# First version of the whole DLRM tower kernel: gathers, three cross layers and the dense tower, as five hand-synchronised engine programs

A Trainium2 kernel in raw Bass, reviewed for correctness before it was run.

## The reference

~~~python
import numpy as np
import jax
import jax.numpy as jnp
def _softmax(x, axis=-1):
    return jax.nn.softmax(x, axis=axis)
def _gelu(x):
    return jax.nn.gelu(x, approximate=True)
def _silu(x):
    return jax.nn.silu(x)
def _sigmoid(x):
    return jax.nn.sigmoid(x)
def _layernorm(x, axis=-1, eps=1e-05):
    m = jnp.mean(x, axis=axis, keepdims=True)
    v = jnp.var(x, axis=axis, keepdims=True)
    return (x - m) / jnp.sqrt(v + eps)
def _scatter_add(tgt, idx, src, axis=0):
    return tgt.at[idx].add(src)
def _segment_sum(src, seg, n):
    return jax.ops.segment_sum(src, seg, n)
kernel_name = 'mk_dlrm_tower_d1_rec_r8_269da2'
def setup_inputs(seed: int=0):
    np.random.seed(seed)
    _w = jnp.asarray
    def _rec_inputs():
        import jax
        import jax.numpy as jnp
        _tk = jax.random.key(seed)
        dense_ctx = jax.random.normal(jax.random.fold_in(_tk, 190), (512, 16), jnp.float32)
        ids = jnp.stack([jax.random.randint(jax.random.fold_in(_tk, 200 + f), (512,), 0, v, jnp.int32) for f, v in enumerate([12500, 125000, 125000, 125000, 1250, 12500, 12500, 12500, 1250, 125000, 1000, 1250, 1250, 12500, 12500, 1250, 12500, 1000, 1000, 125000, 1250, 12500, 12500, 12500, 1250, 12500, 1000, 1000, 1000, 12500, 1000, 1250, 1250, 125000, 1000, 1000, 1250, 125000, 1250])], axis=1)
        tbl_0 = 0.05 * jax.random.normal(jax.random.fold_in(_tk, 500 + 0), (12500, 16), jnp.float32)
        tbl_1 = 0.05 * jax.random.normal(jax.random.fold_in(_tk, 500 + 1), (125000, 16), jnp.float32)
        tbl_2 = 0.05 * jax.random.normal(jax.random.fold_in(_tk, 500 + 2), (125000, 16), jnp.float32)
        tbl_3 = 0.05 * jax.random.normal(jax.random.fold_in(_tk, 500 + 3), (125000, 16), jnp.float32)
        tbl_4 = 0.05 * jax.random.normal(jax.random.fold_in(_tk, 500 + 4), (1250, 16), jnp.float32)
        tbl_5 = 0.05 * jax.random.normal(jax.random.fold_in(_tk, 500 + 5), (12500, 16), jnp.float32)
        tbl_6 = 0.05 * jax.random.normal(jax.random.fold_in(_tk, 500 + 6), (12500, 16), jnp.float32)
        tbl_7 = 0.05 * jax.random.normal(jax.random.fold_in(_tk, 500 + 7), (12500, 16), jnp.float32)
        tbl_8 = 0.05 * jax.random.normal(jax.random.fold_in(_tk, 500 + 8), (1250, 16), jnp.float32)
        tbl_9 = 0.05 * jax.random.normal(jax.random.fold_in(_tk, 500 + 9), (125000, 16), jnp.float32)
        tbl_10 = 0.05 * jax.random.normal(jax.random.fold_in(_tk, 500 + 10), (1000, 16), jnp.float32)
        tbl_11 = 0.05 * jax.random.normal(jax.random.fold_in(_tk, 500 + 11), (1250, 16), jnp.float32)
        tbl_12 = 0.05 * jax.random.normal(jax.random.fold_in(_tk, 500 + 12), (1250, 16), jnp.float32)
        tbl_13 = 0.05 * jax.random.normal(jax.random.fold_in(_tk, 500 + 13), (12500, 16), jnp.float32)
        tbl_14 = 0.05 * jax.random.normal(jax.random.fold_in(_tk, 500 + 14), (12500, 16), jnp.float32)
        tbl_15 = 0.05 * jax.random.normal(jax.random.fold_in(_tk, 500 + 15), (1250, 16), jnp.float32)
        tbl_16 = 0.05 * jax.random.normal(jax.random.fold_in(_tk, 500 + 16), (12500, 16), jnp.float32)
        tbl_17 = 0.05 * jax.random.normal(jax.random.fold_in(_tk, 500 + 17), (1000, 16), jnp.float32)
        tbl_18 = 0.05 * jax.random.normal(jax.random.fold_in(_tk, 500 + 18), (1000, 16), jnp.float32)
        tbl_19 = 0.05 * jax.random.normal(jax.random.fold_in(_tk, 500 + 19), (125000, 16), jnp.float32)
        tbl_20 = 0.05 * jax.random.normal(jax.random.fold_in(_tk, 500 + 20), (1250, 16), jnp.float32)
        tbl_21 = 0.05 * jax.random.normal(jax.random.fold_in(_tk, 500 + 21), (12500, 16), jnp.float32)
        tbl_22 = 0.05 * jax.random.normal(jax.random.fold_in(_tk, 500 + 22), (12500, 16), jnp.float32)
        tbl_23 = 0.05 * jax.random.normal(jax.random.fold_in(_tk, 500 + 23), (12500, 16), jnp.float32)
        tbl_24 = 0.05 * jax.random.normal(jax.random.fold_in(_tk, 500 + 24), (1250, 16), jnp.float32)
        tbl_25 = 0.05 * jax.random.normal(jax.random.fold_in(_tk, 500 + 25), (12500, 16), jnp.float32)
        tbl_26 = 0.05 * jax.random.normal(jax.random.fold_in(_tk, 500 + 26), (1000, 16), jnp.float32)
        tbl_27 = 0.05 * jax.random.normal(jax.random.fold_in(_tk, 500 + 27), (1000, 16), jnp.float32)
        tbl_28 = 0.05 * jax.random.normal(jax.random.fold_in(_tk, 500 + 28), (1000, 16), jnp.float32)
        tbl_29 = 0.05 * jax.random.normal(jax.random.fold_in(_tk, 500 + 29), (12500, 16), jnp.float32)
        tbl_30 = 0.05 * jax.random.normal(jax.random.fold_in(_tk, 500 + 30), (1000, 16), jnp.float32)
        tbl_31 = 0.05 * jax.random.normal(jax.random.fold_in(_tk, 500 + 31), (1250, 16), jnp.float32)
        tbl_32 = 0.05 * jax.random.normal(jax.random.fold_in(_tk, 500 + 32), (1250, 16), jnp.float32)
        tbl_33 = 0.05 * jax.random.normal(jax.random.fold_in(_tk, 500 + 33), (125000, 16), jnp.float32)
        tbl_34 = 0.05 * jax.random.normal(jax.random.fold_in(_tk, 500 + 34), (1000, 16), jnp.float32)
        tbl_35 = 0.05 * jax.random.normal(jax.random.fold_in(_tk, 500 + 35), (1000, 16), jnp.float32)
        tbl_36 = 0.05 * jax.random.normal(jax.random.fold_in(_tk, 500 + 36), (1250, 16), jnp.float32)
        tbl_37 = 0.05 * jax.random.normal(jax.random.fold_in(_tk, 500 + 37), (125000, 16), jnp.float32)
        tbl_38 = 0.05 * jax.random.normal(jax.random.fold_in(_tk, 500 + 38), (1250, 16), jnp.float32)
        _rk = jax.random.fold_in(_tk, 7)
        W_top1 = 0.05 * jax.random.normal(jax.random.fold_in(_tk, 801), (400, 512), jnp.float32)
        W_top2 = 0.0441942 * jax.random.normal(jax.random.fold_in(_tk, 802), (512, 256), jnp.float32)
        W_top3 = 0.0625 * jax.random.normal(jax.random.fold_in(_tk, 803), (256, 1), jnp.float32)
        b_top1 = jnp.zeros((512,), jnp.float32)
        b_top2 = jnp.zeros((256,), jnp.float32)
        return (dense_ctx, ids, tbl_0, tbl_1, tbl_2, tbl_3, tbl_4, tbl_5, tbl_6, tbl_7, tbl_8, tbl_9, tbl_10, tbl_11, tbl_12, tbl_13, tbl_14, tbl_15, tbl_16, tbl_17, tbl_18, tbl_19, tbl_20, tbl_21, tbl_22, tbl_23, tbl_24, tbl_25, tbl_26, tbl_27, tbl_28, tbl_29, tbl_30, tbl_31, tbl_32, tbl_33, tbl_34, tbl_35, tbl_36, tbl_37, tbl_38, W_top1, b_top1, W_top2, b_top2, W_top3)
    dense_ctx, ids, tbl_0, tbl_1, tbl_2, tbl_3, tbl_4, tbl_5, tbl_6, tbl_7, tbl_8, tbl_9, tbl_10, tbl_11, tbl_12, tbl_13, tbl_14, tbl_15, tbl_16, tbl_17, tbl_18, tbl_19, tbl_20, tbl_21, tbl_22, tbl_23, tbl_24, tbl_25, tbl_26, tbl_27, tbl_28, tbl_29, tbl_30, tbl_31, tbl_32, tbl_33, tbl_34, tbl_35, tbl_36, tbl_37, tbl_38, W_top1, b_top1, W_top2, b_top2, W_top3 = _rec_inputs()
    def _L0_rec_setup():
        import jax, jax.numpy as jnp
        import numpy as np
        B, F0, D = (256, 39, 16)
        CROSS = [128, 128, 128]
        key = jax.random.key(seed)
        k0, k1, k2, k3 = jax.random.split(key, 4)
        inputs = jax.random.normal(k0, (B, F0, D), dtype=jnp.float32)
        f0 = jax.random.normal(k1, (F0 * F0, CROSS[0]), dtype=jnp.float32) * 0.05
        f1 = jax.random.normal(k2, (CROSS[0] * F0, CROSS[1]), dtype=jnp.float32) * 0.05
        f2 = jax.random.normal(k3, (CROSS[1] * F0, CROSS[2]), dtype=jnp.float32) * 0.05
        return {'inputs': inputs, 'f0': f0, 'f1': f1, 'f2': f2}
    _L0_rec_all = _L0_rec_setup()
    _L0_rec_in = {k: v for k, v in _L0_rec_all.items() if k in ('f0', 'f1', 'f2')}
    del _L0_rec_all
    return {'dense_ctx': dense_ctx, 'ids': ids, 'tbl_0': tbl_0, 'tbl_1': tbl_1, 'tbl_2': tbl_2, 'tbl_3': tbl_3, 'tbl_4': tbl_4, 'tbl_5': tbl_5, 'tbl_6': tbl_6, 'tbl_7': tbl_7, 'tbl_8': tbl_8, 'tbl_9': tbl_9, 'tbl_10': tbl_10, 'tbl_11': tbl_11, 'tbl_12': tbl_12, 'tbl_13': tbl_13, 'tbl_14': tbl_14, 'tbl_15': tbl_15, 'tbl_16': tbl_16, 'tbl_17': tbl_17, 'tbl_18': tbl_18, 'tbl_19': tbl_19, 'tbl_20': tbl_20, 'tbl_21': tbl_21, 'tbl_22': tbl_22, 'tbl_23': tbl_23, 'tbl_24': tbl_24, 'tbl_25': tbl_25, 'tbl_26': tbl_26, 'tbl_27': tbl_27, 'tbl_28': tbl_28, 'tbl_29': tbl_29, 'tbl_30': tbl_30, 'tbl_31': tbl_31, 'tbl_32': tbl_32, 'tbl_33': tbl_33, 'tbl_34': tbl_34, 'tbl_35': tbl_35, 'tbl_36': tbl_36, 'tbl_37': tbl_37, 'tbl_38': tbl_38, 'W_top1': W_top1, 'b_top1': b_top1, 'W_top2': W_top2, 'b_top2': b_top2, 'W_top3': W_top3, 'L0_rec_f0': _L0_rec_in['f0'], 'L0_rec_f1': _L0_rec_in['f1'], 'L0_rec_f2': _L0_rec_in['f2']}
def reference(dense_ctx, ids, tbl_0, tbl_1, tbl_2, tbl_3, tbl_4, tbl_5, tbl_6, tbl_7, tbl_8, tbl_9, tbl_10, tbl_11, tbl_12, tbl_13, tbl_14, tbl_15, tbl_16, tbl_17, tbl_18, tbl_19, tbl_20, tbl_21, tbl_22, tbl_23, tbl_24, tbl_25, tbl_26, tbl_27, tbl_28, tbl_29, tbl_30, tbl_31, tbl_32, tbl_33, tbl_34, tbl_35, tbl_36, tbl_37, tbl_38, W_top1, b_top1, W_top2, b_top2, W_top3, L0_rec_f0, L0_rec_f1, L0_rec_f2):
    import jax
    import jax.numpy as jnp
    def _L0_rec_ref(inputs, f0, f1, f2):
        import jax, jax.numpy as jnp
        import numpy as np
        B, F0, D = (256, 39, 16)
        CROSS = [128, 128, 128]
        filters = [f0, f1, f2]
        x0 = inputs
        xk = inputs
        outs = []
        for W in filters:
            b, f, d = x0.shape
            g = xk.shape[1]
            z = jnp.einsum('bfd,bgd->bfgd', x0, xk).reshape(b, f * g, d)
            cur = jnp.einsum('bpd,pm->bmd', z, W)
            outs.append(cur)
            xk = cur
        result = jnp.concatenate(outs, axis=1)
        return jnp.sum(result, axis=-1)
    e = jnp.stack([tbl_0[ids[:, 0]], tbl_1[ids[:, 1]], tbl_2[ids[:, 2]], tbl_3[ids[:, 3]], tbl_4[ids[:, 4]], tbl_5[ids[:, 5]], tbl_6[ids[:, 6]], tbl_7[ids[:, 7]], tbl_8[ids[:, 8]], tbl_9[ids[:, 9]], tbl_10[ids[:, 10]], tbl_11[ids[:, 11]], tbl_12[ids[:, 12]], tbl_13[ids[:, 13]], tbl_14[ids[:, 14]], tbl_15[ids[:, 15]], tbl_16[ids[:, 16]], tbl_17[ids[:, 17]], tbl_18[ids[:, 18]], tbl_19[ids[:, 19]], tbl_20[ids[:, 20]], tbl_21[ids[:, 21]], tbl_22[ids[:, 22]], tbl_23[ids[:, 23]], tbl_24[ids[:, 24]], tbl_25[ids[:, 25]], tbl_26[ids[:, 26]], tbl_27[ids[:, 27]], tbl_28[ids[:, 28]], tbl_29[ids[:, 29]], tbl_30[ids[:, 30]], tbl_31[ids[:, 31]], tbl_32[ids[:, 32]], tbl_33[ids[:, 33]], tbl_34[ids[:, 34]], tbl_35[ids[:, 35]], tbl_36[ids[:, 36]], tbl_37[ids[:, 37]], tbl_38[ids[:, 38]]], axis=1)
    z = _L0_rec_ref(e, L0_rec_f0, L0_rec_f1, L0_rec_f2)
    z = z.reshape(z.shape[0], -1)
    h = jnp.concatenate([z, dense_ctx], axis=1)
    h = jnp.maximum(h @ W_top1 + b_top1, 0.0)
    h = jnp.maximum(h @ W_top2 + b_top2, 0.0)
    y = h @ W_top3
    return y
_drawn_inputs = setup_inputs
def setup_inputs(seed=0):
    import zlib
    import numpy as np
    out = dict(_drawn_inputs(seed))
    spreads = {'b_top1': (0.0, 0.671), 'b_top2': (0.0, 0.301)}
    factors = {'tbl_0': 4.583,
     'tbl_1': 4.976,
     'tbl_2': 5.033,
     'tbl_3': 4.994,
     'tbl_4': 4.666,
     'tbl_5': 5.174,
     'tbl_6': 4.84,
     'tbl_7': 4.661,
     'tbl_8': 4.897,
     'tbl_9': 4.291,
     'tbl_10': 5.447,
     'tbl_11': 4.551,
     'tbl_12': 4.697,
     'tbl_13': 4.578,
     'tbl_14': 4.909,
     'tbl_15': 5.197,
     'tbl_16': 5.602,
     'tbl_17': 4.91,
     'tbl_18': 5.197,
     'tbl_19': 4.785,
     'tbl_20': 4.899,
     'tbl_21': 4.981,
     'tbl_22': 4.548,
     'tbl_23': 4.634,
     'tbl_24': 4.348,
     'tbl_25': 4.385,
     'tbl_26': 4.674,
     'tbl_27': 5.091,
     'tbl_28': 4.852,
     'tbl_29': 4.753,
     'tbl_30': 5.076,
     'tbl_31': 4.392,
     'tbl_32': 4.746,
     'tbl_33': 5.199,
     'tbl_34': 4.915,
     'tbl_35': 4.753,
     'tbl_36': 4.959,
     'tbl_37': 4.94,
     'tbl_38': 5.031,
     'L0_rec_f1': 5.387,
     'L0_rec_f2': 8.0}
    for name, (base, spread) in spreads.items():
        noise = np.random.default_rng([zlib.crc32(name.encode()), seed]).standard_normal(out[name].shape)
        drawn = base * np.exp(spread * noise) if base else spread * noise
        out[name] = jnp.asarray(drawn.astype(out[name].dtype))
    for name, factor in factors.items():
        out[name] = (out[name] * factor).astype(out[name].dtype)
    return out
~~~

## The kernel

A first version; none has passed the check yet.

The kernel handles 512 samples in four chunks of 128: it gathers 39 embeddings per sample and transposes them to a (sample, dim)-by-feature layout. The first cross layer is built from the 780 symmetric products, and the second splits its multiply-accumulate between VectorE and a ScalarE/GpSimd pair. The third layer uses only per-sample Gram blocks, because its output is summed over the embedding dim. Large matmuls use float32r high and low parts to keep near-fp32 accuracy. Preparation of the next group and the previous chunk's tower are interleaved with the current group, and the middle chunks run in a per-engine `Fori`.

~~~python
from contextlib import ExitStack
import concourse.bass as bass
from concourse import mybir
F32 = mybir.dt.float32
F32R = mybir.dt.float32r
I32 = mybir.dt.int32
ALU = mybir.AluOpType
ACT = mybir.ActivationFunctionType
AX_X = mybir.AxisListType.X
P = 128
NF = 39
D = 16
M = 128
NB = 512
NCHUNK = NB // P
GROUPS = 4
TILES = 4
BT = P // D
BG = BT * TILES
COLS = BG * D
TPC = GROUPS * TILES
NK = NF // 2 + 1
KB = 3
ZB = -(-NK // KB)
XW = NF + NK - 1
FB = 4
KIND = "DADADADADD"
NBANK = len(KIND)
SLOTS = TILES * NBANK
WIDTH = [min(FB, NF - FB * j) for j in range(NBANK)]
YB = 4
STT = sum(w for w, k in zip(WIDTH, KIND) if k == "D")
MUL = sum(w for w, k in zip(WIDTH, KIND) if k == "A")
NA = KIND.count("A")
ADDS = NA
PROD0, STEP = 8, 3
TRANS0 = PROD0 + 3
L1_LAG = 5
CUR_SLOT = TRANS0 + STEP * (ZB - 1) + L1_LAG + 1
GRAM = 8
GATHERS = -(-NF // 3)
H1, H2 = 512, 256
N1, N2 = H1 // P, H2 // P
ND = 16
def stt_count(tile, j):
    return tile * STT + sum(w for w, k in zip(WIDTH[:j + 1], KIND) if k == "D")
def mul_count(tile, j):
    return tile * MUL + sum(w for w, k in zip(WIDTH[:j + 1], KIND) if k == "A")
def krows(k):
    return NF * min(KB, NK - KB * k)
def build(nc, dense_ctx, ids, tables, w_top1, b_top1, w_top2, b_top2, w_top3, f0, f1, f2,
          identity, sample_mask, out):
    with ExitStack() as ctx:
        def sb(name, shape, dt=F32):
            return ctx.enter_context(nc.sbuf_tensor(name, shape, dt))
        def psum(name, shape):
            return ctx.enter_context(nc.psum_tensor(name, shape, F32))
        def sem(name):
            return ctx.enter_context(nc.semaphore(name))
        ident = sb("ident", [P, P])
        mask = sb("mask", [P, BT])
        ids_sb = sb("ids_sb", [P, NF], I32)
        xg = sb("xg", [P, NF, D])
        xt = sb("xt", [NF, P * D])
        xs = sb("xs", [P, GROUPS, TILES, XW])
        zp = sb("zp", [P, 3, TILES, KB * NF])
        z_hi = sb("z_hi", [P, 3, COLS], F32R)
        z_lo = sb("z_lo", [P, 3, COLS], F32R)
        wa = sb("wa", [P, ZB, M])
        wb = sb("wb", [P, ZB, M])
        ws = sb("ws", [P, ZB, M])
        ws_hi = sb("ws_hi", [P, ZB, M], F32R)
        ws_lo = sb("ws_lo", [P, ZB, M], F32R)
        w1 = sb("w1", [P, NF * M])
        w1_hi = sb("w1_hi", [P, NF * M], F32R)
        w1_lo = sb("w1_lo", [P, NF * M], F32R)
        w2 = sb("w2", [P, NF, M])
        c_hi = sb("c_hi", [P, 2, COLS], F32R)
        c_lo = sb("c_lo", [P, 2, COLS], F32R)
        scaled = sb("scaled", [P, 2, NA, FB * M])
        psumg = sb("psumg", [P, 2, FB * M])
        part = sb("part", [P, 2, 4, M])
        half = sb("half", [P, 2, 2, M])
        cur2 = sb("cur2", [P, 2, M])
        xd = sb("xd", [P, 2, BT, NF + 1])
        gs = sb("gs", [P, NF + 1, P])
        z1 = sb("z1", [P, P])
        z1m = sb("z1m", [P, P])
        z2m = sb("z2m", [P, P])
        z3m = sb("z3m", [P, P])
        wt1 = sb("wt1", [P, 3, H1])
        wt1d = sb("wt1d", [ND, H1])
        wt2 = sb("wt2", [P, N1, H2])
        wt3 = sb("wt3", [P, N2])
        b1 = sb("b1", [P, N1])
        b2 = sb("b2", [P, N2])
        dn = sb("dn", [P, NCHUNK, ND])
        dnt = sb("dnt", [ND, NB])
        h1s = sb("h1s", [P, N1, P])
        h2s = sb("h2s", [P, N2, P])
        ysb = sb("ysb", [1, NB])
        y_ps = psum("y_ps", [P, YB, FB * M])
        t_ps = psum("t_ps", [P, 2, COLS])
        c_ps = psum("c_ps", [P, COLS])
        m_ps = psum("m_ps", [P, COLS])
        ident_in = sem("ident_in")
        pairs_in = sem("pairs_in")
        pairs_zero = sem("pairs_zero")
        w1_in = sem("w1_in")
        w2_in = sem("w2_in")
        top_in = sem("top_in")
        dense_in = sem("dense_in")
        ids_in = sem("ids_in")
        gathered = sem("gathered")
        ones_set = sem("ones_set")
        ws_sum = sem("ws_sum")
        ws_high = sem("ws_high")
        ws_low = sem("ws_low")
        w1_high = sem("w1_high")
        w1_low = sem("w1_low")
        turned = sem("turned")
        turned_out = sem("turned_out")
        multiplied = sem("multiplied")
        z_turned = sem("z_turned")
        z_high = sem("z_high")
        z_low = sem("z_low")
        l1_step = sem("l1_step")
        c_high = sem("c_high")
        c_low = sem("c_low")
        z1_sum = sem("z1_sum")
        z1_kept = sem("z1_kept")
        y_ready = sem("y_ready")
        stt_done = sem("stt_done")
        mul_done = sem("mul_done")
        add_done = sem("add_done")
        half_done = sem("half_done")
        cur2_ready = sem("cur2_ready")
        xd_ready = sem("xd_ready")
        gram_ready = sem("gram_ready")
        gram_out = sem("gram_out")
        z2_kept = sem("z2_kept")
        tail_ready = sem("tail_ready")
        tail_out = sem("tail_out")
        y_out = sem("y_out")
        def wait(eng, s, n):
            if not isinstance(n, int) or n > 0:
                eng.wait_ge(s, n)
        def turn1_count(chunk, piece):
            return chunk * 8 + 1 + piece + 1
        def turn2_count(chunk, q):
            return chunk * 8 + 5 + q + 1
        ids_rows = ids.rearrange("(c p) f -> c p f", p=P)
        out_rows = out.rearrange("(c b) o -> c (o b)", b=P)
        def pair_loads():
            flat = f0
            for k in range(NK):
                kb, r0 = divmod(k, KB)
                r0 *= NF
                for lo, hi in ((0, NF - k), (NF - k, NF)):
                    if hi <= lo:
                        continue
                    first = lo * NF + (lo + k) % NF
                    a = flat[first:first + (hi - lo - 1) * (NF + 1) + 1:NF + 1, :]
                    yield wa[r0 + lo:r0 + hi, kb, :], a
                    if k:
                        first = ((lo + k) % NF) * NF + lo
                        b = flat[first:first + (hi - lo - 1) * (NF + 1) + 1:NF + 1, :]
                        yield wb[r0 + lo:r0 + hi, kb, :], b
        pair_list = list(pair_loads())
        block = ctx.enter_context(nc.Block())
        @block.sync
        def _(sp):
            def load_ids(chunk):
                sp.dma_start(ids_sb[:], ids_rows[chunk]).then_inc(ids_in, 16)
            def send(chunk):
                sp.wait_ge(tail_out, 4 * chunk + 4)
                sp.dma_start(out_rows[chunk:chunk + 1], ysb[:, chunk * P:(chunk + 1) * P]).then_inc(y_out, 16)
            load_ids(0)
            sp.dma_start(ident[:], identity).then_inc(ident_in, 16)
            sp.dma_start(mask[:], sample_mask).then_inc(ident_in, 16)
            sp.dma_start(w1[:].rearrange("g (f m) -> g f m", m=M),
                         f1.rearrange("(f g) m -> g f m", g=P)).then_inc(w1_in, 16)
            sp.wait_ge(pairs_zero, 1)
            for to, of in pair_list[0::2]:
                sp.dma_start(to, of).then_inc(pairs_in, 16)
            sp.dma_start(w2[:], f2.rearrange("(f g) m -> g f m", g=P)).then_inc(w2_in, 16)
            sp.wait_ge(gathered, 16 * NF)
            load_ids(1)
            for c in range(2, NCHUNK):
                sp.wait_ge(gathered, 16 * NF * c)
                load_ids(c)
                send(c - 2)
            send(NCHUNK - 2)
            send(NCHUNK - 1)
            sp.wait_ge(y_out, 16 * NCHUNK)
        @block.gpsimd
        def _(pool):
            def gather(feats):
                for f in feats:
                    nc.gpsimd.indirect_dma_start(
                        xg[:, f, :], None, tables[f],
                        bass.IndirectOffsetOnAxis(ap=ids_sb[:, f:f + 1], axis=0)).then_inc(gathered, 16)
            nc.gpsimd.memset(wb[:], 0.0).then_inc(pairs_zero, 1)
            pool.wait_ge(ids_in, 16)
            gather(range(NF))
            pool.wait_ge(ident_in, 32)
            for u in range(2):
                nc.gpsimd.tensor_copy(xd[:, u, :, NF], mask[:]).then_inc(ones_set, 1)
            pool.wait_ge(ones_set, 2)
            def chunk(c, first=False, last=False):
                for q in range(GROUPS):
                    for t in range(TILES):
                        tile = c * TPC + q * TILES + t
                        u = t % 2
                        if t == 0:
                            pool.wait_ge(turned_out, turn2_count(c, q))
                        wait(pool, gram_ready, tile - 1)
                        nc.gpsimd.tensor_tensor(
                            xd[:, u, :, 0:NF],
                            mask[:].unsqueeze(2).to_broadcast([P, BT, NF]),
                            xs[:, q, t, 0:NF].unsqueeze(1).to_broadcast([P, BT, NF]),
                            ALU.mult).then_inc(xd_ready, 1)
                        for a in range(1, NA):
                            pool.wait_ge(mul_done, tile * MUL + FB * (a + 1))
                            wait(pool, add_done, tile * ADDS + a - 1)
                            prev = scaled[:, u, 0, :] if a == 1 else psumg[:, (a - 1) % 2, :]
                            nc.gpsimd.tensor_tensor(psumg[:, a % 2, :], prev, scaled[:, u, a, :],
                                                    ALU.add).then_inc(add_done, 1)
                        pool.wait_ge(add_done, tile * ADDS + NA - 1)
                        wait(pool, cur2_ready, tile - 1)
                        if q == 0 and t == 0 and not last:
                            pool.wait_ge(ids_in, 16 * (c + 2))
                            pool.wait_ge(turned, turn1_count(c, 3))
                        g = psumg[:, (NA - 1) % 2, :].rearrange("p (h m) -> p h m", m=2 * M)
                        nc.gpsimd.tensor_tensor(
                            part[:, u, 2:4, :].rearrange("p h m -> p (h m)"),
                            g[:, 0, :], g[:, 1, :], ALU.add).then_inc(add_done, 1)
                        if q < 3 and not last:
                            lo = GATHERS * q + GATHERS * t // TILES
                            hi = GATHERS * q + GATHERS * (t + 1) // TILES
                            gather(range(lo, hi))
            chunk(0, first=True)
            with pool.Fori(1, NCHUNK - 1) as c:
                chunk(c)
            chunk(NCHUNK - 1, last=True)
        @block.scalar
        def _(act):
            def turned_dense():
                act.wait_ge(turned, 1)
                nc.scalar.copy(dnt[:], t_ps[0:ND, 0, :]).then_inc(turned_out, 1)
            def turn1_out(chunk, piece, bank):
                act.wait_ge(turned, turn1_count(chunk, piece))
                to = xt[:].rearrange("f (b d) -> f d b", d=D)[:, 4 * piece:4 * piece + 4, :]
                nc.scalar.copy(to, t_ps[0:NF, bank, :].rearrange("f (d b) -> f d b", b=P)
                               ).then_inc(turned_out, 1)
            def turn2_out(chunk, q, bank):
                act.wait_ge(turned, turn2_count(chunk, q))
                of = t_ps[:, bank, 0:TILES * NF].rearrange("p (t f) -> p t f", f=NF)
                nc.scalar.copy(xs[:, q, :, 0:NF], of)
                nc.scalar.copy(xs[:, q, :, NF:XW], of[:, :, 0:XW - NF]).then_inc(turned_out, 1)
            def z_high_out(g, k, bank):
                act.wait_ge(z_turned, g * ZB + k + 1)
                wait(act, l1_step, g * ZB + k - 2 if k >= 3 else g * ZB)
                nc.scalar.copy(z_hi[0:krows(k), k % 3, :], t_ps[0:krows(k), bank, :]
                               ).then_inc(z_high, 1)
            def c_high_out(g, u):
                act.wait_ge(l1_step, (g + 1) * ZB)
                nc.scalar.copy(c_hi[:, u, :], c_ps[:]).then_inc(c_high, 1)
            def keep_z1(c):
                act.wait_ge(z1_sum, GROUPS * (c + 1))
                nc.scalar.copy(z1m[:], z1[:]).then_inc(z1_kept, 1)
            def gram_read(tile, b0):
                act.wait_ge(gram_ready, tile + 1)
                nc.scalar.copy(gs[:, :, b0:b0 + BT],
                               m_ps[:, 0:BT * (NF + 1)].rearrange("p (b f) -> p f b", f=NF + 1)
                               ).then_inc(gram_out, 1)
            def keep_z2(c):
                act.wait_ge(gram_out, TPC * (c + 1))
                nc.scalar.copy(z2m[:], gs[:, NF, :]).then_inc(z2_kept, 1)
            def z3_out(c):
                act.wait_ge(tail_ready, 4 * c + 1)
                nc.scalar.copy(z3m[:], m_ps[:, 0:P]).then_inc(tail_out, 1)
            def h1_out(c):
                act.wait_ge(tail_ready, 4 * c + 2)
                for n in range(N1):
                    last = nc.scalar.activation(h1s[:, n, :], m_ps[:, n * P:(n + 1) * P], ACT.Relu,
                                                bias=b1[:, n:n + 1])
                last.then_inc(tail_out, 1)
            def h2_out(c):
                act.wait_ge(tail_ready, 4 * c + 3)
                for n in range(N2):
                    last = nc.scalar.activation(h2s[:, n, :], m_ps[:, n * P:(n + 1) * P], ACT.Relu,
                                                bias=b2[:, n:n + 1])
                last.then_inc(tail_out, 1)
            def y_read(c):
                act.wait_ge(tail_ready, 4 * c + 4)
                nc.scalar.copy(ysb[:, bass.ds(c * P, P)], m_ps[0:1, 0:P]).then_inc(tail_out, 1)
            def multiply(tile, q, t, j):
                a = KIND[:j].count("A")
                act.wait_ge(y_ready, tile * NBANK + j + 1)
                wait(act, add_done, (tile - 2) * ADDS + max(a, 1))
                for i in range(FB):
                    f = FB * j + i
                    nc.scalar.activation(
                        scaled[:, t % 2, a, i * M:(i + 1) * M],
                        y_ps[:, (t * NBANK + j) % YB, i * M:(i + 1) * M], ACT.Copy,
                        scale=xs[:, q, t, f:f + 1]).then_inc(mul_done, 1)
            for to, of in pair_list[1::2]:
                if to is pair_list[1][0]:
                    act.wait_ge(pairs_zero, 1)
                act.dma_start(to, of).then_inc(pairs_in, 16)
            act.dma_start(dn[:], dense_ctx.rearrange("(c p) n -> p c n", p=P)).then_inc(dense_in, 16)
            act.dma_start(wt1[:], w_top1[0:3 * M, :].rearrange("(k p) n -> p k n", p=P)).then_inc(top_in, 16)
            act.dma_start(wt1d[:], w_top1[3 * M:3 * M + ND, :]).then_inc(top_in, 16)
            act.dma_start(wt2[:], w_top2.rearrange("(k p) n -> p k n", p=P)).then_inc(top_in, 16)
            act.dma_start(wt3[:], w_top3).then_inc(top_in, 16)
            act.dma_start(b1[:], b_top1).then_inc(top_in, 16)
            act.dma_start(b2[:], b_top2).then_inc(top_in, 16)
            act.wait_ge(w1_in, 16)
            nc.scalar.copy(w1_hi[:], w1[:]).then_inc(w1_high, 1)
            act.wait_ge(ws_sum, 1)
            for k in range(ZB):
                nc.scalar.copy(ws_hi[0:krows(k), k, :], ws[0:krows(k), k, :]).then_inc(ws_high, 1)
            turned_dense()
            for piece in range(4):
                turn1_out(0, piece, (1 + piece) % 2)
            turn2_out(0, 0, 5 % 2)
            for k in range(ZB):
                z_high_out(0, k, (6 + k) % 2)
            c_high_out(0, 0)
            act.wait_ge(top_in, 96)
            def chunk(c, first=False, last=False):
                bank = 13
                for q in range(GROUPS):
                    prep = not (last and q == GROUPS - 1)
                    g1 = c * GROUPS + q + 1
                    for s in range(SLOTS):
                        t, j = divmod(s, NBANK)
                        tile = c * TPC + q * TILES + t
                        if q == GROUPS - 1 and s == 0:
                            keep_z1(c)
                        if KIND[j] == "A":
                            multiply(tile, q, t, j)
                        if prep:
                            if q < 3 and s == 1:
                                turn2_out(c, q + 1, bank % 2)
                                bank += 1
                            if q == 3 and 1 <= s <= 4:
                                turn1_out(c + 1, s - 1, bank % 2)
                                bank += 1
                            if q == 3 and s == 7:
                                turn2_out(c + 1, 0, bank % 2)
                                bank += 1
                            k, r = divmod(s - TRANS0 - 1, STEP)
                            if r == 0 and 0 <= k < ZB:
                                z_high_out(g1, k, bank % 2)
                                bank += 1
                            if s == CUR_SLOT:
                                c_high_out(g1, (q + 1) % 2)
                        if j == GRAM + 1 and not (first and q == 0 and t == 0):
                            gram_read(tile - 1, (q * BG + t * BT - BT) % P)
                        if not first:
                            if q == 0 and s == GRAM + 1:
                                keep_z2(c - 1)
                            if q == 0 and s == 17:
                                z3_out(c - 1)
                            if q == 0 and s == 25:
                                h1_out(c - 1)
                            if q == 0 and s == 33:
                                h2_out(c - 1)
                            if q == 1 and s == 2:
                                y_read(c - 1)
            chunk(0, first=True)
            with act.Fori(1, NCHUNK - 1) as c:
                chunk(c)
            c = NCHUNK - 1
            chunk(c, last=True)
            gram_read(NCHUNK * TPC - 1, P - BT)
            keep_z2(c)
            z3_out(c)
            h1_out(c)
            h2_out(c)
            y_read(c)
        @block.vector
        def _(dve):
            def products(g, k, q):
                if k == 0:
                    dve.wait_ge(turned_out, turn2_count(*q))
                wait(dve, z_turned, g * ZB + k - 2 if k >= 3 else g * ZB)
                nk = min(KB, NK - KB * k)
                w = xs[:, q[1], :, KB * k:KB * k + nk + NF - 1]
                ahead = bass.AP(tensor=w.tensor, offset=w.offset,
                                ap=[w.ap[0], w.ap[1], [1, nk], [1, NF]])
                of = xs[:, q[1], :, 0:NF].unsqueeze(2).to_broadcast([P, TILES, nk, NF])
                to = zp[:, k % 3, :, 0:nk * NF].rearrange("p t (k f) -> p t k f", f=NF)
                nc.vector.tensor_tensor(to, of, ahead, ALU.mult).then_inc(multiplied, 1)
            def z_low_out(g, k, bank):
                dve.wait_ge(z_high, g * ZB + k + 1)
                r = krows(k)
                nc.vector.tensor_tensor(z_lo[0:r, k % 3, :], t_ps[0:r, bank, :],
                                        z_hi[0:r, k % 3, :].bitcast(F32), ALU.subtract).then_inc(z_low, 1)
            def c_low_out(g, u):
                dve.wait_ge(c_high, g + 1)
                nc.vector.tensor_tensor(c_lo[:, u, :], c_ps[:], c_hi[:, u, :].bitcast(F32),
                                        ALU.subtract).then_inc(c_low, 1)
            def z1_out(g, q, kept):
                dve.wait_ge(l1_step, (g + 1) * ZB)
                wait(dve, z1_kept, kept)
                nc.vector.tensor_reduce(z1[:, q * BG:(q + 1) * BG],
                                        c_ps[:].rearrange("m (b d) -> m b d", d=D), AX_X,
                                        ALU.add).then_inc(z1_sum, 1)
            def accumulate(tile, q, t, j):
                dve.wait_ge(y_ready, tile * NBANK + j + 1)
                done = stt_count(0, j) - WIDTH[j]
                for i in range(WIDTH[j]):
                    n = done + i
                    f = FB * j + i
                    y = y_ps[:, (t * NBANK + j) % YB, i * M:(i + 1) * M]
                    to = part[:, t % 2, n % 2, :]
                    x = xs[:, q, t, f:f + 1]
                    if n < 2:
                        wait(dve, half_done, tile - 1)
                        nc.vector.tensor_scalar(to, y, x, None, ALU.mult).then_inc(stt_done, 1)
                    else:
                        dve.wait_ge(stt_done, tile * STT + n - 1)
                        nc.vector.scalar_tensor_tensor(out=to, in0=y, scalar=x, in1=to, op0=ALU.mult,
                                                       op1=ALU.add).then_inc(stt_done, 1)
            def finish(tile, u):
                dve.wait_ge(stt_done, (tile + 1) * STT)
                dve.wait_ge(add_done, (tile + 1) * ADDS)
                nc.vector.tensor_tensor(half[:, u, :, :], part[:, u, 0:2, :], part[:, u, 2:4, :],
                                        ALU.add).then_inc(half_done, 1)
                dve.wait_ge(half_done, tile + 1)
                wait(dve, gram_ready, tile - 1)
                nc.vector.tensor_tensor(cur2[:, u, :], half[:, u, 0, :], half[:, u, 1, :],
                                        ALU.add).then_inc(cur2_ready, 1)
            dve.wait_ge(pairs_in, 16 * len(pair_list))
            for k in range(ZB):
                last = nc.vector.tensor_tensor(ws[0:krows(k), k, :], wa[0:krows(k), k, :],
                                               wb[0:krows(k), k, :], ALU.add)
            last.then_inc(ws_sum, 1)
            for k in range(ZB):
                dve.wait_ge(ws_high, k + 1)
                nc.vector.tensor_tensor(ws_lo[0:krows(k), k, :], ws[0:krows(k), k, :],
                                        ws_hi[0:krows(k), k, :].bitcast(F32), ALU.subtract).then_inc(ws_low, 1)
            dve.wait_ge(w1_high, 1)
            nc.vector.tensor_tensor(w1_lo[:], w1[:], w1_hi[:].bitcast(F32), ALU.subtract).then_inc(w1_low, 1)
            for k in range(ZB):
                products(0, k, (0, 0))
                if k:
                    z_low_out(0, k - 1, (6 + k - 1) % 2)
            z_low_out(0, ZB - 1, (6 + ZB - 1) % 2)
            c_low_out(0, 0)
            z1_out(0, 0, 0)
            def chunk(c, first=False, last=False):
                bank = 13
                for q in range(GROUPS):
                    prep = not (last and q == GROUPS - 1)
                    g1 = c * GROUPS + q + 1
                    nxt = (c, q + 1) if q < 3 else (c + 1, 0)
                    if prep:
                        bank += 5 if q == 3 else 1
                    for s in range(SLOTS):
                        t, j = divmod(s, NBANK)
                        tile = c * TPC + q * TILES + t
                        if KIND[j] == "D":
                            accumulate(tile, q, t, j)
                        if prep:
                            k, r = divmod(s - PROD0, STEP)
                            if r == 0 and 0 <= k < ZB:
                                products(g1, k, nxt)
                            k, r = divmod(s - TRANS0 - 2, STEP)
                            if r == 0 and 0 <= k < ZB:
                                z_low_out(g1, k, bank % 2)
                                bank += 1
                            if s == CUR_SLOT + 1:
                                c_low_out(g1, (q + 1) % 2)
                            if s == CUR_SLOT + 2:
                                z1_out(g1, nxt[1], c + 1 if q == 3 else (c if not first else 0))
                        if j == 4 and not (first and q == 0 and t == 0):
                            finish(tile - 1, (t + 1) % 2)
            chunk(0, first=True)
            with dve.Fori(1, NCHUNK - 1) as c:
                chunk(c)
            chunk(NCHUNK - 1, last=True)
            finish(NCHUNK * TPC - 1, 1)
        @block.tensor
        def _(pe):
            def bank_free(g, k):
                if k < 0:
                    g, k = g - 1, k + ZB
                wait(pe, z_low, g * ZB + k + 1)
            def turn_dense():
                pe.wait_ge(dense_in, 16)
                pe.wait_ge(ident_in, 32)
                for c in range(NCHUNK):
                    last = nc.tensor.transpose(t_ps[0:ND, 0, c * P:(c + 1) * P], dn[:, c, :], ident[:])
                last.then_inc(turned, 1)
            def turn1_waits(chunk, piece, g):
                if piece == 0:
                    pe.wait_ge(gathered, 16 * NF * (chunk + 1))
                if piece < 2:
                    bank_free(g, piece - 2)
                else:
                    pe.wait_ge(turned_out, turn1_count(chunk, piece - 2))
            def turn2_waits(chunk, q, g):
                pe.wait_ge(turned_out, turn1_count(chunk, 3))
                bank_free(g, -2)
            def turn1(piece, bank):
                for i in range(4):
                    d = 4 * piece + i
                    last = nc.tensor.transpose(t_ps[0:NF, bank, i * P:(i + 1) * P], xg[:, :, d], ident[:])
                last.then_inc(turned, 1)
            def turn2(q, bank):
                for t in range(TILES):
                    a = (q * TILES + t) * P
                    last = nc.tensor.transpose(t_ps[:, bank, t * NF:(t + 1) * NF], xt[:, a:a + P],
                                               ident[0:NF, 0:NF])
                last.then_inc(turned, 1)
            def z_turn(g, k, bank, after):
                pe.wait_ge(multiplied, g * ZB + k + 1)
                after()
                r = krows(k)
                for t in range(TILES):
                    last = nc.tensor.transpose(t_ps[0:r, bank, t * P:(t + 1) * P], zp[:, k % 3, t, 0:r],
                                               ident[:])
                last.then_inc(z_turned, 1)
            def layer1(g, k):
                if k == 0:
                    wait(pe, z1_sum, g)
                    wait(pe, c_low, g)
                r = krows(k)
                pe.wait_ge(z_high, g * ZB + k + 1)
                nc.tensor.matmul(c_ps[:], ws_hi[0:r, k, :], z_hi[0:r, k % 3, :], start=(k == 0), stop=False)
                nc.tensor.matmul(c_ps[:], ws_lo[0:r, k, :], z_hi[0:r, k % 3, :], start=False, stop=False)
                pe.wait_ge(z_low, g * ZB + k + 1)
                nc.tensor.matmul(c_ps[:], ws_hi[0:r, k, :], z_lo[0:r, k % 3, :], start=False,
                                 stop=(k == ZB - 1)).then_inc(l1_step, 1)
            def layer2(tile, q, t, j, g, others=lambda: None):
                u = q % 2
                if t == 0 and j == 0:
                    pe.wait_ge(c_high, g)
                    pe.wait_ge(c_low, g)
                pj, pt = j - YB, tile
                if pj < 0:
                    pj, pt = pj + NBANK, tile - 1
                if KIND[pj] == "D":
                    wait(pe, stt_done, stt_count(pt, pj))
                else:
                    wait(pe, mul_done, mul_count(pt, pj))
                n = WIDTH[j] * M
                w = slice(FB * j * M, FB * j * M + n)
                to = y_ps[:, (t * NBANK + j) % YB, 0:n]
                hi = c_hi[:, u, t * P:(t + 1) * P]
                lo = c_lo[:, u, t * P:(t + 1) * P]
                nc.tensor.matmul(to, hi, w1_hi[:, w], start=True, stop=False)
                nc.tensor.matmul(to, hi, w1_lo[:, w], start=False, stop=False)
                others()
                nc.tensor.matmul(to, lo, w1_hi[:, w], start=False, stop=True).then_inc(y_ready, 1)
            def gram(tile, u, tails):
                pe.wait_ge(cur2_ready, tile + 1)
                pe.wait_ge(xd_ready, tile + 1)
                wait(pe, gram_out, tile)
                if tails is not None:
                    pe.wait_ge(tail_out, tails)
                nc.tensor.matmul(m_ps[:, 0:BT * (NF + 1)], cur2[:, u, :],
                                 xd[:, u, :, :].rearrange("p b f -> p (b f)"), start=True,
                                 stop=True).then_inc(gram_ready, 1)
            def layer3(c, lo, hi):
                if lo == 0:
                    pe.wait_ge(gram_out, TPC * (c + 1))
                for f in range(lo, min(hi, NF)):
                    last = nc.tensor.matmul(m_ps[:, 0:P], w2[:, f, :], gs[:, f, :], start=(f == 0),
                                            stop=(f == NF - 1))
                if hi >= NF:
                    last.then_inc(tail_ready, 1)
            def tower1(c, grams, n):
                if n == 0:
                    pe.wait_ge(gram_out, grams)
                    pe.wait_ge(tail_out, 4 * c + 1)
                    pe.wait_ge(z1_kept, c + 1)
                    pe.wait_ge(z2_kept, c + 1)
                to = m_ps[:, n * P:(n + 1) * P]
                w = slice(n * P, (n + 1) * P)
                for k, z in enumerate((z1m, z2m, z3m)):
                    nc.tensor.matmul(to, wt1[:, k, w], z[:], start=(n == 0 and k == 0), stop=False,
                                     skip_group_check=True)
                d = bass.ds(c * P, P)
                last = nc.tensor.matmul(to, wt1d[:, w], dnt[:, d], start=False, stop=(n == N1 - 1),
                                        skip_group_check=True)
                if n == N1 - 1:
                    last.then_inc(tail_ready, 1)
            def tower2(c, grams, n):
                if n == 0:
                    pe.wait_ge(gram_out, grams)
                    pe.wait_ge(tail_out, 4 * c + 2)
                for k in range(N1):
                    last = nc.tensor.matmul(m_ps[:, n * P:(n + 1) * P], wt2[:, k, n * P:(n + 1) * P],
                                            h1s[:, k, :], start=(n == 0 and k == 0),
                                            stop=(n == N2 - 1 and k == N1 - 1), skip_group_check=True)
                if n == N2 - 1:
                    last.then_inc(tail_ready, 1)
            def tower3(c, grams):
                pe.wait_ge(gram_out, grams)
                pe.wait_ge(tail_out, 4 * c + 3)
                for k in range(N2):
                    last = nc.tensor.matmul(m_ps[0:1, 0:P], wt3[:, k:k + 1], h2s[:, k, :],
                                            start=(k == 0), stop=(k == N2 - 1))
                last.then_inc(tail_ready, 1)
            turn_dense()
            for piece in range(4):
                turn1_waits(0, piece, 0)
                if piece == 1:
                    pe.wait_ge(turned_out, 1)
                turn1(piece, (1 + piece) % 2)
            turn2_waits(0, 0, 0)
            turn2(0, 1)
            pe.wait_ge(ws_low, ZB)
            for k in range(ZB):
                z_turn(0, k, (6 + k) % 2,
                       (lambda: None) if k == 0 else (lambda: pe.wait_ge(turned_out, turn2_count(0, 0)))
                       if k == 1 else (lambda: bank_free(0, k - 2)))
                if k:
                    layer1(0, k - 1)
            layer1(0, ZB - 1)
            pe.wait_ge(w1_low, 1)
            pe.wait_ge(top_in, 96)
            pe.wait_ge(w2_in, 16)
            def chunk(c, first=False, last=False):
                bank = 13
                for q in range(GROUPS):
                    prep = not (last and q == GROUPS - 1)
                    g1 = c * GROUPS + q + 1
                    for s in range(SLOTS):
                        t, j = divmod(s, NBANK)
                        tile = c * TPC + q * TILES + t
                        def others():
                            if prep and q < 3 and s == 0:
                                turn2_waits(c, q + 1, g1)
                            if prep and q == 3 and s < 4:
                                turn1_waits(c + 1, s, g1)
                            if prep and q == 3 and s == 6:
                                turn2_waits(c + 1, 0, g1)
                        layer2(tile, q, t, j, g1, others)
                        if prep:
                            if q < 3 and s == 0:
                                turn2(q + 1, bank % 2)
                                bank += 1
                            if q == 3 and s < 4:
                                turn1(s, bank % 2)
                                bank += 1
                            if q == 3 and s == 6:
                                turn2(0, bank % 2)
                                bank += 1
                            k, r = divmod(s - TRANS0, STEP)
                            if r == 0 and 0 <= k < ZB:
                                def after():
                                    if k >= 2:
                                        bank_free(g1, k - 2)
                                    elif q == 3:
                                        pe.wait_ge(turned_out, turn2_count(c + 1, 0))
                                    else:
                                        pe.wait_ge(turned_out, turn2_count(c, q + 1))
                                        bank_free(g1, -1)
                                z_turn(g1, k, bank % 2, after)
                                bank += 1
                            k, r = divmod(s - TRANS0 - L1_LAG, STEP)
                            if r == 0 and 0 <= k < ZB:
                                layer1(g1, k)
                        if j == GRAM and not (first and q == 0 and t == 0):
                            between = not first and 1 <= q * TILES + t <= 4
                            gram(tile - 1, (t + 1) % 2, 4 * (c - 1) + q * TILES + t if between else None)
                        if not first:
                            if q == 0 and 9 <= s <= 16:
                                layer3(c - 1, 5 * (s - 9), 5 * (s - 8))
                            if q == 0 and 21 <= s < 21 + N1:
                                tower1(c - 1, TPC * c + 1, s - 21)
                            if q == 0 and 31 <= s < 31 + N2:
                                tower2(c - 1, TPC * c + 2, s - 31)
                            if q == 1 and s == 1:
                                tower3(c - 1, TPC * c + 3)
            chunk(0, first=True)
            with pe.Fori(1, NCHUNK - 1) as c:
                chunk(c)
            c = NCHUNK - 1
            chunk(c, last=True)
            n = NCHUNK * TPC
            gram(n - 1, 1, None)
            layer3(c, 0, NF)
            for i in range(N1):
                tower1(c, n, i)
            for i in range(N2):
                tower2(c, n, i)
            tower3(c, n)
def kernel(**inputs):
    import numpy as _np
    import concourse.bacc as _bacc
    from concourse import mybir as _mybir
    from concourse.bass_utils import run_bass_kernel_spmd as _run
    nc = _bacc.Bacc("TRN2", target_bir_lowering=False, num_devices=1)
    arrays = {}
    def given(name, a):
        a = _np.ascontiguousarray(a)
        arrays[f"in_{name}_dram"] = a
        return nc.dram_tensor(f"in_{name}_dram", a.shape, _mybir.dt.from_np(a.dtype), kind="ExternalInput").ap()
    identity = _np.eye(P, dtype=_np.float32)
    sample_mask = _np.repeat(_np.eye(BT, dtype=_np.float32), D, axis=0)
    args = [given(n, inputs[n]) for n in ("dense_ctx", "ids")]
    args.append([given(f"tbl_{f}", inputs[f"tbl_{f}"]) for f in range(NF)])
    args += [given("W_top1", inputs["W_top1"]),
             given("b_top1", _np.asarray(inputs["b_top1"]).reshape(N1, P).T),
             given("W_top2", inputs["W_top2"]),
             given("b_top2", _np.asarray(inputs["b_top2"]).reshape(N2, P).T),
             given("W_top3", _np.asarray(inputs["W_top3"]).reshape(N2, P).T)]
    args += [given(n, inputs[n]) for n in ("L0_rec_f0", "L0_rec_f1", "L0_rec_f2")]
    args += [given("identity", identity), given("sample_mask", sample_mask)]
    out = nc.dram_tensor("out_0_dram", (NB, 1), _mybir.dt.float32, kind="ExternalOutput").ap()
    build(nc, *args, out)
    r = _run(nc, [arrays], core_ids=[0])
    return r.results[0]["out_0_dram"]
~~~

## The check

The check is the build for the chip, then a run in the instruction-level simulator with its race detector on. The run must end, and the outputs must be finite and agree with the reference within bounds. The ways it can end:

A. it passes
B. a data race: two accesses to the same memory (SBUF, PSUM or DRAM) that nothing orders, a PSUM bank conflict among them
C. a semaphore race: a wait that different increments can meet, or an increment or clear that is not ordered with a wait and can change what the wait sees
D. deadlock or hang: instructions wait on each other for ever, whether the build finds the cycle, the simulator stops, or the run times out
E. NaN or inf turns up in an output or on the way
F. wrong values: finite, but they differ from the reference by more than the check allows
G. a read of memory that was never written or still holds another tile's data, or an access out of bounds
H. the build refuses the kernel: no space, an operand or instruction that the hardware rules do not allow, or a check of the builder such as low-precision accumulation
I. the chip stops the program with an error

## The review, before the run

**`t_ps`, two banks shared by all transposes.** The prologue makes 13 uses: one dense, four `turn1`, one `turn2` and seven z. A chunk makes 3·8+12 = 36, which is even, so restarting at `bank = 13` keeps the parity on PE, ScalarE and VectorE. VectorE's `bank += 5 if q == 3 else 1` skips the uses it does not read. Every reuse waits on the use two back. `turn2` waits for z5 through `bank_free(g, -2)`, z0 waits for z6 or for `turn1` piece 3, z1 waits for `turn2`, and later blocks wait for `bank_free(g1, k - 2)`. `z_low` implies `z_high`, so ScalarE and VectorE never read one bank together.

**`y_ps`, four banks.** SLOTS = 40 is a multiple of 4, so the rotation continues across groups. PE waits for the consumer four slots back with `stt_count(pt, pj)` or `mul_count(pt, pj)`. STT = 23 and MUL = 16 match the instructions issued. For the first four slots of tile 0 these targets are at most 0 and are skipped.

**`c_ps` and `m_ps`.** `layer1` with k = 0 waits for `z1_sum` and `c_low`. On `m_ps`, grams fall in slots 8, 18, 28 and 38. `layer3` runs in 9–16, `tower1` in 21–24, `tower2` in 31–32, and `tower3` in slot 1 of the next group. The `tails` waits 4(c-1)+1 to +4 match `tail_out`. In `tower1` and `tower2` only the first matmul starts the bank, so later column blocks overwrite on clear bits, as the Trainium skill's PSUM page describes.

**Accumulators.** STT n waits for `tile * STT + n - 1`, which covers its input from n-2. `part[.., 0:2]` is reused after `half_done`, and `part[.., 2:4]` after `cur2_ready`. GpSimd makes four adds per tile. `multiply` waits for `(tile - 2) * ADDS + max(a, 1)`, which is the add that consumed that `scaled` slot.

**`z_hi`, `z_lo`, `zp`.** There are three slots and seven blocks. The waits g·7+k-2 (k ≥ 3) and g·7 (k < 3) cover every reuse.

**`xs`, `xt`, `xg`, `ids_sb`.** An `xs` quarter is rewritten three groups after its last readers, ordered through `z_low` and the grams. `xg` is refilled only after `turned` reaches `turn1_count(c, 3)`. `ids_sb` is reloaded only after the full `gathered` count. Gather slices 0–3–6–9–13 in three groups give 39.

**Deadlock.** In slots, products(k) is at 8+3k, transpose at 11+3k, `z_high` at 12+3k, `z_low` at 13+3k and layer 1 at 16+3k. Each wait points to an earlier slot in this chain. At q = 3, `others()` holds slot 0 for the gathers. These need only tile 16c+11's adds, whose inputs are already issued. SP's `send(0)` precedes `load_ids(3)`, but chunk 1 meets it without `load_ids(3)`.

**Semaphores.** Each compute semaphore has one in-order incrementer. DMA waits take full totals: 77·16 pair loads, 6·16 for the tower and 39·16 per chunk.

**Indexing and unwritten memory.** Pair rows k+40i stay below 1521. XW = 58 covers index 19+38 = 57. `wb` is zeroed for k = 0 before any load lands. The 78-row last block and the 384-column last bank are read at those sizes. Weight reshapes and the z1, z2, z3, dense order match the reference.

**Operands.** GpSimd never touches PSUM. VectorE reads at most one PSUM tensor per instruction. The product patterns have three free dimensions. All float32r operands are written as float32r.

**Numerics.** Dropping the low·low product leaves an error near fp32 level.

**Least trusted: the SBUF budget.** The tensors add up to about 211,550 bytes per partition. The Trainium skill's SBUF page gives about 208 KiB usable. Only about 1.2 KiB is left, so it fits unless the builder reserves more than that. All eight PSUM banks are used exactly. Second is the builder's acceptance of `Fori` with register waits, and of the `(o b)` rearrange of `out`.

A 64%, B 7%, C 3%, D 5%, E 1%, F 6%, G 3%, H 10%, I 1%.

Forecast: A

## The result

The version passed the check.

## Why

The build accepted the kernel, and the simulator run ended with its race detector on and with outputs inside the bounds. That settles race, hang, NaN and budget for this run. The reasons below come from the code. The slips are not run.

**`xd`, two slots.** Without a wait, GpSimd could write `xd[:, u, :, 0:NF]` for a tile while PE is still using the same slot for two tiles earlier. `gram(tile - 2)` stands at j = 8 of tile - 1, but the latest PE slot that GpSimd's last add there depends on is j = 7. `wait(pool, gram_ready, tile - 1)` closes that gap. A target one lower would let GpSimd overwrite the matmul's operand.

**`m_ps`, one bank for grams and tower.** In a chunk after the first, `layer3` ends in slot 16, ScalarE reads it in slot 17, and the next gram stands in slot 18. PE's `y_ps` wait in slot 18 covers only VectorE's bank of slot 14, so it does not show that `z3_out` has run. The gram's `pe.wait_ge(tail_out, tails)` does, with targets 4(c-1)+1 to 4(c-1)+4 for the four grams that follow `layer3` and the three tower stages. One less at any of the first three would let a gram land on an unread result; before the fourth, PE's `y_ps` wait in slot 7 already follows `y_read`, which stands ahead of slot 3's multiplies on ScalarE. `gs` has one buffer and is refilled only after the gram in slot 18, which follows `layer3` in PE's program; `z3_out` makes ScalarE wait for `layer3` too.

**`m_ps` flags.** A gram writes 320 columns with `start=True`. `tower1` sets `start` only at n = 0, k = 0, and each later column block overwrites on cleared bits. Without any start, the tower would add onto the bank's contents in every column whose bits an earlier matmul had left set.

**`y_ps`, four banks.** The bank is `(t * NBANK + j) % YB`, and the wait covers the consumer four slots back. Ten is not a multiple of four, so `j % YB` alone would reuse bank 0 for j = 8 and the next tile's j = 0, two slots apart, with the wait still four back. Forty slots per group are a multiple of four, so group boundaries fit.

**`t_ps`, two banks.** The prologue uses 13 turns and a chunk 36, so `bank = 13` has the right parity in every trip. VectorE skips the turns it does not read with `bank += 5 if q == 3 else 1`. Both steps are odd, and that is what counts. With no skip, VectorE would subtract `z_hi` from the other bank in groups q = 0 and q = 2.

**Gathers.** `if q < 3 and not last` places all 39 behind tiles 0 to 11 of a chunk. PE waits for them inside `layer2` of tile 12, before that bank's `y_ready`. Had some stood behind tile 12's adds on GpSimd, those adds would need `y_ready` from the waiting PE, and the two would stop each other.

**DMA counts.** Waits use full totals. `load_ids` waits for all earlier gathers, so gathers of two chunks never fill one count together.

**Cross layer 1.** Since 39 is odd, offsets 1 to 19 name each unordered pair once. `wa` and `wb` hold both weights, and `wb` is zero for offset 0.

**Space.** About 211.5 kB per partition and all eight PSUM banks were accepted.

The evidence does not show which waits are indispensable. Some have a second path: the `cur2` wait on `gram_ready` in `finish` also follows from PE order, because the tile's last `y_ready` comes after that gram. No run leaves a wait out, and how near the outputs came to the bounds is not shown.

## On a chip

Nothing shown ran on a chip, so real timing, speed and the rounding of the float32r copies there stay open. The Trainium skill's PSUM page says that two engines on one bank and quadrant at once raise an error and spoil data on silicon; the waits in the code are meant to exclude this, and only the simulator has confirmed it.

## The review in hindsight

The forecast was right. The deciding step was laying the engines' programs on one slot table: grams in 8, 18, 28 and 38, tower stages between them, and, for the preparation chain, "Each wait points to an earlier slot". Together with the turn counts of 13 and 36, that closed the bank and deadlock questions with numbers.

There is one real gap. The review never treats `xd`. That double buffer is filled by GpSimd and read by PE, and its only close guard is `wait(pool, gram_ready, tile - 1)`; the in-order programs do not supply that ordering by another route. `gs` and `psumg` also go unmentioned. `psumg` is safe because the next tile's first add waits for all earlier adds. These omissions did not change the result.

The doubts about the SBUF budget, the register waits in `Fori` and the `(o b)` rearrange were fair to leave open on the code alone. The build accepted all three.

## What to carry to other kernels

When several in-order engine programs share small rotating buffers, write them on one slot table and check for each reuse which completion wait, directly or through the other engine's program order, reaches the last reader. Start with buffers whose last reader stands later in the other engine's program than the work the writer has already waited for. Where a loop restarts a bank counter at a constant, count the uses per trip and the uses each engine skips, modulo the number of banks.
